# A change to a kernel

A Trainium2 kernel in raw Bass. Each change is traced through the code before it is run; then its result is given, and at the end why.

## The inputs

The reference program's inputs, by name, type and shape:

~~~text
x: float32 [12500, 128]
src: int32 [212500]
dst: int32 [212500]
edge_type_8: int32 [212500]
L0_gnn_w1: float32 [8, 128, 128]
L0_gnn_sl1: float32 [128, 128]
L0_gnn_b1: float32 [128]
L0_gnn_w2: float32 [8, 128, 128]
L0_gnn_sl2: float32 [128, 128]
L0_gnn_b2: float32 [128]
L1_gnn_W1: float32 [128, 128]
L1_gnn_b1: float32 [128]
L1_gnn_W2: float32 [128, 128]
L1_gnn_b2: float32 [128]
~~~

## The kernel

This version passes the check below. Parts that the changes do not touch are left out, as marked.

~~~python
import concourse.bass as bass
from concourse import mybir
from contextlib import ExitStack
F32 = mybir.dt.float32
I32 = mybir.dt.int32
BF16 = mybir.dt.bfloat16
U8 = mybir.dt.uint8
ALU = mybir.AluOpType
ACT = mybir.ActivationFunctionType
AX = mybir.AxisListType
P = 128
D = 128
# ... lines 13 to 16 left out
KG = 7
# ... lines 18 to 20 left out
RING = 8
PAIR = 2
PR = RING // PAIR
PT = PAIR * KG
# ... lines 25 to 29 left out
NG = NT // KG
IT = NG // RING
# ... lines 32 to 36 left out
    def of(self, h):
        return self.tiles[h - self.at * PAIR]
FULL = Part(0, [KG] * RING)
LEFT = Part(0, [min(KG, TILES - g * KG) for g in range(IT * RING, NG)])
LEFT_PARTS = [Part(0, LEFT.tiles[:PAIR]), Part(1, LEFT.tiles[PAIR:])]
ENDS = len(LEFT.pairs)
NGP = NG // PAIR
OFFS = 16
assert NT % KG == 0 and min(LEFT.tiles) > 0 and NG % PAIR == 0 and RING % PAIR == 0 and PR % BUFS == 0
assert LEFT.groups % PAIR == 0 and BUFS < ENDS < PR and PAIR == BUFS and PT <= OFFS
CH = 512
CB = CH // P
NCH = -(-N // CH)
LASTN = N - (NCH - 1) * CH
LASTB = -(-LASTN // P)
NB = (NCH - 1) * CB + LASTB
NPAD = NB * P
assert LASTB == 2
ACC = NPAD + GN
NODE_BITS = 5
NODES = 1 << NODE_BITS
COLS = GN // NODES + 1
SPOTS = COLS * NODES
DEG_COLS = NPAD // NODES
assert CH % NODES == 0 and NPAD % NODES == 0
DEG_PARTS = 4
DEG_ROWS = DEG_COLS // DEG_PARTS
assert DEG_COLS % DEG_PARTS == 0 and DEG_ROWS <= P
OWN = (UN - 2, UN - 1)
# ... lines 66 to 73 stand in the diff
HEAD = (NCH - 1) * CH
EARLY = [0, PT, PT + KG]
TURN = PR - 1
assert LEFT_PARTS[1].at + len(LEFT_PARTS[1].pairs) == TURN and max(EARLY) <= PT + KG
class Chain:
    def __init__(self, eng, sem, base):
        self.eng, self.sem, self.base, self.n = eng, sem, base, 0
    def then(self, ins):
        ins.then_inc(self.sem, 1)
        self.n += 1
        self.eng.wait_ge(self.sem, self.base + self.n)
def gate(eng, passed):
    eng.sem_inc(passed, 1)
def bc_last(ap, n):
    return ap.unsqueeze(len(ap.shape)).broadcast_to([*ap.shape, n])
def build(nc, x, src, dst, rel, w1, sl1, b1, w2, sl2, b2, gw1, gb1, gw2, gb2, out):
    with ExitStack() as top:
        def sb(name, shape, dt=F32):
            return top.enter_context(nc.sbuf_tensor(name, shape, dt))
        def scratch(name, *shape):
            return nc.dram_tensor(name, shape, F32, kind="Internal").ap()
        x1_d, part_d, h_d = (scratch(n, NPAD, D) for n in ("x1_d", "part_d", "h_d"))
        dinv_d = scratch("dinv_d", NPAD)
        own_d = nc.dram_tensor("own_d", (IT + 1, len(OWN), P), I32, kind="Internal").ap()
        c = Shared()
        c.W = [sb("w1s", [P, NREL, D]), sb("w2s", [P, NREL, D])]
        c.SL = [sb("sl1s", [P, D]), sb("sl2s", [P, D])]
        c.B = [sb("b1s", [P, 1]), sb("b2s", [P, 1])]
        c.GW = [sb("gw1s", [P, D]), sb("gw2s", [P, D])]
        c.GB = [sb("gb1s", [P, 1]), sb("gb2s", [P, D])]
# ... lines 104 to 110 left out
        c.idx = sb("idx", [P, UN], I32)
# ... lines 112 to 117 left out
        c.off_i = sb("off_i", [1, NGP, OFFS], I32)
# ... lines 119 to 125 left out
        c.acc = sb("acc", [P, ACC])
# ... lines 127 to 133 left out
        loads = [(c.W[0], w1.rearrange("r i o -> i r o")), (c.W[1], w2.rearrange("r i o -> i r o")),
                 (c.SL[0], sl1), (c.SL[1], sl2), (c.GW[0], gw1), (c.GW[1], gw2),
                 (c.B[0], b1.rearrange("(p a) -> p a", a=1)), (c.B[1], b2.rearrange("(p a) -> p a", a=1)),
                 (c.GB[0], gb1.rearrange("(p a) -> p a", a=1)), (c.GB[1], gb2.partition_broadcast(P))]
# ... lines 138 to 177 left out
class Shared:
    pass
# ... lines 180 to 182 left out
class Blocks:
    def __init__(self, nc, ctx):
        def sb(name, shape, dt=F32):
            return ctx.enter_context(nc.sbuf_tensor(f"b_{name}", shape, dt))
        self.spot = sb("spot", [P, NT])
        self.gs_low, self.gs_block, self.gb_i = sb("gs_low", [P, NG], I32), sb("gs_block", [P, NG]), sb("gb_i", [1, NG], I32)
class Early:
    BATCH = CB
    def __init__(self, nc, top, c):
# ... lines 192 to 194 left out
        self.idx, self.src, self.kept = sb("idx", [P, max(EARLY)], I32), sb("src", [P, max(EARLY)]), sb("kept", [P, max(EARLY)])
# ... lines 196 to 199 left out
        self.hots = [c.acc[:, b * w:(b + 1) * w].rearrange("p (a e) -> p a e", a=LASTB) for b in range(2)]
        self.chunk = c.acc[:, 2 * w:2 * w + LASTB * D].rearrange("p (a f) -> p a f", a=LASTB)
# ... lines 202 to 207 left out
    def of(self, g):
        tiles = range(EARLY[g.turns])
        return [tiles[t:t + self.BATCH] for t in tiles[::self.BATCH]], sum(-(-n // self.BATCH) for n in EARLY[:g.turns])
# ... lines 211 to 213 left out
    def pe(self, pe, g):
        batches, before = self.of(g)
# ... lines 216 to 224 left out
        pe.wait_ge(self.chunk_in, 16 * g.turns)
# ... lines 226 to 237 left out
    def dve(self, dve, g):
        batches, before = self.of(g)
# ... lines 240 to 250 left out
        for b, tiles in enumerate(batches):
            dve.wait_ge(self.found, before + b + 1)
            for j, t in enumerate(tiles):
# ... lines 254 to 256 left out
                ins = dve.scalar_tensor_tensor(row, row, self.kept[:, t:t + 1], self.found_ps[b % 2][:, j * P:(j + 1) * P],
                                               ALU.mult, ALU.add)
# ... lines 259 to 261 left out
    def zero(self, act, g, zeroed):
        batches, before = self.of(g)
        zero(act, self.c, self.c.acc[:, self.used:]).then_inc(zeroed, 1)
        act.wait_ge(self.fixed, before + len(batches))
        zero(act, self.c, self.c.acc[:, 0:self.used]).then_inc(zeroed, 1)
class Prologue:
    def __init__(self, nc, ctx, c, early, blocks, edges, loads):
        def sb(name, shape, dt=F32):
            return ctx.enter_context(nc.sbuf_tensor(f"p_{name}", shape, dt))
        def sem(name):
            return c.top.enter_context(nc.semaphore(f"p_{name}"))
        self.nc, self.c, self.early, self.blocks, self.edges, self.loads = nc, c, early, blocks, edges, loads
        w = NTB * P
        part = [c.acc[0:TB, i * w:(i + 1) * w] for i in range(6)]
# ... lines 276 to 278 left out
        assert 6 * w <= ACC and UN * P <= E
# ... lines 280 to 287 left out
        (self.padded, self.consts, self.ident, self.weights_in, self.early_in, self.early_turned, self.dve_cast,
         self.act_cast, self.tiles, self.turned, self.node_src_out, self.lo_hi_rel_out, self.steps, self.zeroed,
         self.ready, self.iota_in, self.own_moved) = (
            sem(n) for n in ("padded", "consts", "ident", "weights_in", "early_in", "early_turned", "dve_cast",
                             "act_cast", "tiles", "turned", "node_src_out", "lo_hi_rel_out", "steps", "zeroed",
                             "ready", "iota_in", "own_moved"))
        self.raw_in = [sem(f"raw_in{n}") for n in range(3)]
# ... lines 295 to 300 left out
        before = (NTB - 1) * TB
# ... lines 302 to 316 left out
        for to, of in self.loads:
# ... lines 318 to 339 left out
    def pe(self, pe, idx_ready):
# ... lines 341 to 362 left out
        pe.wait_ge(idx_ready, PR)
# ... lines 364 to 386 left out
    def act(self, act):
# ... lines 388 to 390 left out
        for m in range(self.BANKS):
            act.wait_ge(self.turned, m + 1)
            self.place(act.copy, c.node, 0, m).then_inc(self.node_src_out, 1)
        act.wait_ge(self.raw_in[self.REL], 48)
        act.copy(self.rawf[self.REL], self.raw[self.REL]).then_inc(self.act_cast, 1)
        act.wait_ge(self.raw_in[self.SRC], 48)
        act.copy(self.rawf[self.SRC], self.raw[self.SRC]).then_inc(self.act_cast, 1)
        for m in range(self.BANKS):
            act.wait_ge(self.turned, 4 * self.BANKS + m + 1)
            self.place(act.copy, c.src_i, 0, m).then_inc(self.node_src_out, 1)
# ... lines 401 to 403 left out
        zero(act, c, c.acc[:, :]).then_inc(self.zeroed, 1)
        act.wait_ge(self.own_moved, 48)
        act.wait_ge(self.ready, 1)
    def dve(self, dve, t, g):
# ... lines 408 to 413 left out
        dve.tensor_copy(c.idx[:, :], c.psum[self.EARLY_BANK][:, 0:UN]).then_inc(g.idx_ready, PR)
# ... lines 415 to 422 left out
        ch = Chain(dve, self.steps, 0)
# ... lines 424 to 431 left out
        for m in range(self.BANKS):
            dve.wait_ge(self.turned, 2 * self.BANKS + m + 1)
            bank, n = self.bank(m, 0)
            assert n * TB % KG == 0
# ... lines 436 to 445 left out
        node_blocks(dve, c, ch, c.glo, self.blocks)
# ... lines 447 to 451 left out
        ch.then(dve.scalar_tensor_tensor(c.key[:, :], t[1][:, :], float(NREL), c.relf[:, :], ALU.mult, ALU.add))
# ... lines 453 to 467 left out
        ch.then(dve.tensor_scalar(sp[:, 3:4], sp[:, 2:3], 1.0, None, ALU.add))
# ... lines 469 to 471 left out
        ch.then(dve.tensor_scalar(sp[:, 5:6], sp[:, 3:4], float(GN // TN), -1.0, ALU.mult, ALU.add))
        ch.then(dve.tensor_tensor(sp[:, 5:6], sp[:, 5:6], sp[:, 4:5], ALU.mult))
        ch.then(dve.tensor_scalar(sp[:, 2:3], sp[:, 5:6], 1.0, None, ALU.add))
# ... lines 475 to 480 left out
        ch.then(dve.tensor_scalar(c.rounds_i[:, :], sp[0:1, 2:4], sp[0:1, 6:7], None, ALU.add))
# ... lines 482 to 485 left out
        dve.sem_inc(self.ready, 1)
def by_group(a):
    return a[:, :].rearrange("p (g k) -> p g k", k=KG)
def zero(act, c, ap):
    return act.copy(ap, c.zeros_bf[0:ap.shape[0], 0:1].broadcast_to([*ap.shape]))
def window_columns(dve, c, ch, gs, start, t2):
    gsb = bc_last(gs[:, :], KG)
    ch.then(dve.scalar_tensor_tensor(by_group(t2), gsb, float(GN - TN), by_group(start), ALU.add, ALU.min))
    ch.then(dve.tensor_scalar(c.gs8[:, :], gs[0:1, :], float(NREL), None, ALU.mult))
    by_pair = lambda ap: ap.rearrange("o (p j) -> o p j", j=PAIR)
    ch.then(dve.scalar_tensor_tensor(
        c.off_i[:, :, 0:PT].rearrange("o p (j k) -> o p j k", k=KG),
# ... lines 498 to 508 left out
def windows(dve, c, ch, t, blocks):
    t1, t2 = t
    n = ch.n
    ch.then(dve.tensor_scalar(c.gs[:, :], c.glo[:, :], c.step_g[:, 0:1], None, ALU.add))
    if blocks:
        spot = blocks.spot
        node_blocks(dve, c, ch, c.gs, blocks)
# ... lines 516 to 518 left out
        ch.then(dve.scalar_tensor_tensor(spot[:, :], spot[:, :], 1.0, t2[:, :], ALU.add, ALU.mult))
        ch.then(dve.tensor_scalar(c.carry[:, :], c.step_t[:, :], FAR, -1.0, ALU.mult, ALU.add))
        ch.then(dve.tensor_scalar(spot[:, :], spot[:, :], c.carry[:, 0:1], None, ALU.add))
    ch.then(dve.tensor_tensor(by_group(t1), by_group(c.lo_b), bc_last(c.gs[:, :], KG), ALU.max))
    ch.then(dve.tensor_scalar(t1[:, :], t1[:, :], c.step_t[:, 0:1], None, ALU.add))
    window_columns(dve, c, ch, c.gs, t1, t2)
    ch.then(dve.tensor_tensor(t1[:, :], c.node[:, :], t1[:, :], ALU.is_ge))
    ch.then(dve.scalar_tensor_tensor(t2[:, :], t2[:, :], float(NREL), c.relf[:, :], ALU.mult, ALU.add))
    ch.then(dve.scalar_tensor_tensor(t2[:, :], t2[:, :], 1.0, t1[:, :], ALU.add, ALU.mult))
    ch.then(dve.tensor_scalar(c.key[:, :], t2[:, :], -1.0, None, ALU.add))
    ch.then(dve.tensor_scalar(c.step_t[:, :], c.step_t[:, :], float(TN), None, ALU.add))
    ch.then(dve.tensor_scalar(c.carry[:, :], c.step_t[:, :], float(GN), float(GN), ALU.is_ge, ALU.mult))
    ch.then(dve.tensor_tensor(c.step_t[:, :], c.step_t[:, :], c.carry[:, :], ALU.subtract))
    ch.then(dve.tensor_tensor(c.step_g[:, :], c.step_g[:, :], c.carry[:, :], ALU.add))
    assert ch.n - n == window_steps(blocks)
def window_steps(blocks):
    return 28 if blocks else 16
FAR = 1048576.0
class Chunk:
    def __init__(self, q, k, m, s=0, b=CB):
# ... lines 539 to 541 left out
        self.free = m + 1 - s
        self.cols = bass.ds(k * CH, self.n)
        self.blocks = bass.ds(k * CB, b)
# ... lines 545 to 574 left out
class Gathers:
    def __init__(self, nc, top, c, tag, table, which, turns, incs, then):
        def sem(name):
            return top.enter_context(nc.semaphore(f"{tag}_{name}"))
        self.c, self.table, self.which, self.incs = c, table, which, incs
        self.most = N // GN + 2 if which else 4 * (N // GN + 1) + 1
        self.turns, self.then = turns, then
        self.landed = [sem(f"landed{h}") for h in range(RING + PAIR)]
        assert [s.num - self.landed[0].num for s in self.landed] == list(range(RING + PAIR))
        self.own = [[sem(f"own{o}_{b}") for b in range(OWN_SEMS)] for o in range(len(OWN))]
        assert [s.num - self.landed[-1].num for own in self.own for s in own] == list(range(1, len(OWN) * OWN_SEMS + 1))
        self.list_in = [sem(f"list_in{o}") for o in range(len(OWN))]
        self.cleared = sem("cleared")
        self.idx_ready = sem("idx_ready")
        self.summed = sem("summed")
    def place(self, s):
        p, t = divmod(s, PT)
        return (p + self.turns * TURN) % PR * PT + t
    def start(self, pe):
        pe.sem_inc(self.summed, self.incs * PR)
    def pairs_summed(self, q, i, p):
        return q * (self.incs * NGP) + (i * (self.incs * PR) + self.incs * (p + 1))
    def cols(self, p):
        return self.c.idx[:, p * PT:(p + 1) * PT]
    def hand_over(self, act, rounds):
        act.wait_ge(self.idx_ready, rounds * ((IT + 1) * PR) + PR)
        act.sem_inc(self.then.idx_ready, PR)
    def begin(self, eng):
        if self.turns:
            eng.wait_ge(self.c.over, self.turns)
            gate(eng, self.c.passed)
    def take(self, act, p, q, i):
        act.wait_ge(self.idx_ready, (q * (IT + 1) + i - 1) * PR + p + 1)
        act.wait_ge(self.summed, self.pairs_summed(q, i, p))
        act.copy(self.cols(p), self.c.src_i[:, bass.ds(i * UN + p * PT, PT)]).then_inc(self.idx_ready, 1)
    def again(self, act, q):
        for p in range(PR):
            self.take(act, p, q + 1, 0)
    def early(self, pool, rounds, stored):
        then, tiles = self.then, EARLY[self.then.turns]
        last, free = TURN, IT
        if tiles > PT:
            last, free = 0, IT + 1
        pool.wait_ge(self.summed, rounds * (self.incs * NGP) + self.incs * (free * PR + last + 1 - NGP))
        pool.wait_ge(stored, rounds * NCH)
        gate(pool, self.c.passed)
        for t in range(tiles):
            pool.indirect_dma_start(
                out=self.c.rows[:, then.place(t), :], out_offset=None, in_=then.table[0:HEAD, :],
                in_offset=bass.IndirectOffsetOnAxis(ap=self.c.early.idx[:, t:t + 1], axis=0)
            ).then_inc(then.landed[t // KG], 16)
    def run(self, pool, ready, stored):
        def iteration(q, i, part, skip=0, first=False):
            for p in part.pairs:
                if (p + 1) * PT <= skip:
                    continue
                pool.wait_ge(self.idx_ready, (q * (IT + 1) + i) * PR + p + 1)
                gate(pool, self.c.passed)
                for h in range(p * PAIR, (p + 1) * PAIR):
                    for k in range(part.of(h)):
                        s, slot = h * KG + k, h if k < halves(part, h) else RING + h % PAIR
                        if s < skip or (part is FULL and s in (OWN[:BY_ACT] if first else OWN)):
                            continue
                        pool.indirect_dma_start(
                            out=self.c.rows[:, self.place(s), :], out_offset=None, in_=self.table[:, :],
                            in_offset=bass.IndirectOffsetOnAxis(ap=self.c.idx[:, s:s + 1], axis=0)
                        ).then_inc(self.landed[slot], 16)
        def one_round(q, skip=0):
# ... lines 643 to 647 left out
        pool.sem_inc(self.cleared, 1)
        for own in self.own[BY_ACT]:
            pool.sem_inc(own, 1)
        one_round(0, EARLY[self.turns])
# ... lines 652 to 655 left out
        with pool.If(rounds > 1):
            with pool.Fori(1, rounds) as q:
                pool.wait_ge(self.summed, q * (self.incs * NGP) + self.incs * PR)
# ... lines 659 to 661 left out
                pool.sem_clear(range(self.landed[0].num, self.own[-1][-1].num + 1))
                pool.sem_inc(self.cleared, 1)
                for own in self.own[BY_ACT]:
                    pool.sem_inc(own, 1)
                one_round(q)
        pool.end_ifs()
        if self.then is not None:
            self.early(pool, rounds, stored)
    def fetch_list(self, eng, o, i):
        eng.dma_start(self.c.list_i[o][0:1, :], self.c.own_d[bass.ds(i, 1), o, :]).then_inc(self.list_in[o], 16)
    def own_free(self, eng, o, q, i):
        eng.wait_ge(self.summed, self.pairs_summed(q, i, OWN[o] // PT))
# ... lines 674 to 677 left out
    def load_own(self, nc, eng, o, lists):
        c = self.c
        to, table = c.rows[:, self.place(OWN[o]), :].bitcast(U8), self.table.bitcast(U8).rearrange("n b -> (n b)")
        for first in [n * LIST for n in lists]:
            _, starts = nc.values_load_multi_w_load_instructions(
                c.list_i[o][0:1, first:first + LIST], engines=bass.OrderedEngineSet([eng.engine]),
                min_val=0, max_val=(N - 1) * ROW, skip_runtime_bounds_check_because="nodes of the graph")
            for row, start in enumerate(starts, first):
                eng.dma_start(to[row:row + 1, :], table[bass.ds(start, ROW)].unsqueeze(0)
                              ).then_inc(self.own[o][row // (P // OWN_SEMS)], 16)
    def wait_rows(self, pe, part, h, i, k):
        tiles, half = part.of(h), halves(part, h)
        assert OWN == (UN - 2, UN - 1)
        if part is FULL and h == RING - 1:
# ... lines 692 to 696 left out
            if by == BY_SYNC:
                for own in self.own[by]:
                    pe.wait_ge(own, i * rows + rows)
            elif by == BY_ACT:
                for own in self.own[by]:
                    pe.wait_ge(own, i * rows + 1)
# ... lines 703 to 706 left out
def relational_sum(nc, ctx, c, tag, g, W, tail, prologue, early):
    def sb(name, shape, dt=F32):
        return ctx.enter_context(nc.sbuf_tensor(f"{tag}_{name}", shape, dt))
    def sem(name):
        return c.top.enter_context(nc.semaphore(f"{tag}_{name}"))
    most, summed = g.most, g.summed
    S = sb("S", [P, BUFS, PT, TK])
# ... lines 714 to 717 left out
    hot = sb("hot", [P, BUFS, PT, SPOTS], BF16) if counts else None
    placed = sb("placed", [P, BUFS, PAIR, SPOTS], BF16) if counts else None
    hot_ready = sem("hot_ready")
    agg_out = sem("agg_out")
    mixed = sem("mixed")
    added = sem("added")
    counted = sem("counted")
    tallied = sem("tallied")
    steps, table_steps = sem("steps"), sem("table_steps")
    zeroed, zeros = prologue.zeroed if prologue else sem("zeroed"), 2
    agg_ps, mix_ps, cnt_ps = c.psum[0:2], c.psum[2], c.psum[5][0:NODES, 0:PAIR * COLS]
    NIT = IT + ENDS
    blocks = prologue and prologue.blocks
    def sync(sync):
# ... lines 732 to 738 left out
        sync.sem_inc(c.over, 1)
    def scalar(act):
# ... lines 741 to 747 left out
        with act.Fori(0, rounds) as q:
# ... lines 749 to 751 left out
            by_chunk(act, c, q, iteration, tail.act_early, tail.act_late)
            g.list_there(act, BY_ACT, q, IT)
# ... lines 754 to 756 left out
    def gpsimd(pool):
        if prologue:
            prologue.pool(pool)
        g.run(pool, prologue and prologue.ready, tail.stored)
    def tensor(pe):
        g.begin(pe)
        g.start(pe)
        pe.sem_inc(mixed, 1)
# ... lines 765 to 770 left out
        with pe.Fori(0, rounds) as q:
            pe.wait_ge(hot_ready, q * NGP + 1)
            pe.wait_ge(g.cleared, q + 1)
            gate(pe, c.passed)
            def iteration(i, part):
                n = pe.snap(q * NG + i * RING)
                np = pe.snap(q * NGP + i * PR)
# ... lines 778 to 784 left out
                for p in part.pairs:
                    pb = p % BUFS
                    _, offs = nc.values_load_multi_w_load_instructions(
                        c.off_i[0:1, bass.ds(i * PR + p, 1), :], engines=bass.OrderedEngineSet([pe.engine]),
                        min_val=0, max_val=(GN - TN) * NREL, skip_runtime_bounds_check_because="clamped on the chip")
                    for j in range(PAIR):
# ... lines 791 to 811 left out
                        mm.then_inc(summed, 1)
# ... lines 813 to 817 left out
    def vector(dve):
        g.begin(dve)
        dve.sem_inc(added, 1)
        dve.sem_inc(agg_out, BUFS)
        dve.sem_inc(tallied, 1)
# ... lines 823 to 834 left out
        def one_hot(p, q, i, ch):
            b = p % BUFS
            at = bass.ds(i * UN + p * PT, PT)
            dve.wait_ge(summed, g.pairs_summed(q, i, p - BUFS + PR))
            if counts:
                ch.then(dve.tensor_tensor(hot[:, b, :, :], spots.unsqueeze(1).broadcast_to([P, PT, SPOTS]),
                                          bc_last(blocks.spot[:, at], SPOTS), ALU.is_equal))
                with nc.allow_low_precision("counts of at most KG"):
                    dve.tensor_reduce(placed[:, b, :, :], hot[:, b, :, :].rearrange("p (j k) n -> p j n k", k=KG), AX.X,
                                      ALU.add)
            dve.tensor_tensor(S[:, b, :, :], c.iota[:, :].unsqueeze(1).broadcast_to([P, PT, TK]),
# ... lines 846 to 848 left out
        def ahead(part, p):
            return part is FULL or p + BUFS < ENDS
        def part_steps(part):
            adds = part.groups - 1 if part is FULL else len(part.pairs) * (PAIR - 1)
            return (len(part.pairs) + sum(ahead(part, p) for p in part.pairs) if counts else 0) + adds
        left_steps = [part_steps(part) for part in LEFT_PARTS]
        round_steps = first_steps + IT * part_steps(FULL) + sum(left_steps)
        with dve.Fori(0, rounds) as q:
            with dve.If(rounds > 1):
                windows(dve, c, Chain(dve, table_steps, q * window_steps(blocks) + 2), t, blocks)
                gate(dve, c.passed)
            dve.end_ifs()
            ch = Chain(dve, steps, q * round_steps)
# ... lines 862 to 865 left out
            def iteration(i, part):
                np = dve.snap(q * NGP + i * PR)
                before = left_steps[0] if part is LEFT_PARTS[1] else 0
                ch = Chain(dve, steps, q * round_steps + (i * part_steps(FULL) + (first_steps + before)))
# ... lines 870 to 875 left out
                def add(at, starts):
                    dve.wait_ge(mixed, q * NIT + i + (at + 2))
                    for j, start in enumerate(starts):
                        window = c.acc[:, bass.ds(start, GN)]
                        ins = dve.tensor_tensor(window, window, mix_ps[:, j * GN:(j + 1) * GN], ALU.add)
# ... lines 881 to 883 left out
                    dve.wait_ge(added, q * NIT + i + (at + 2))
                blocks_at = load(blocks.gb_i, DEG_COLS) if counts else None
                starts = load(c.gs_i, NPAD) if part is not FULL else None
                n = dve.snap(q * NG + i * RING)
                dve.wait_ge(mixed, q * NIT + i + 1)
                for p in part.pairs:
                    first = (p - part.at) * PAIR
                    for h in range(p * PAIR, (p + 1) * PAIR):
                        dve.wait_ge(summed, n + (h + 1 + RING))
                        dve.tensor_copy(agg[:, h, :, :], agg_ps[h % BUFS][:, :].rearrange("p (n r) -> p n r", r=NREL)
                                        ).then_inc(agg_out, 1)
                    if counts:
                        dve.wait_ge(counted, np + (p + 1))
                        for j in range(PAIR):
                            window = c.found[:, bass.ds(blocks_at[first + j], COLS)]
                            ins = dve.tensor_tensor(window, window, cnt_ps[:, j * COLS:(j + 1) * COLS], ALU.add)
                            if j < PAIR - 1:
                                ch.then(ins)
                        ins.then_inc(tallied, 1)
                    if ahead(part, p):
                        one_hot((p + BUFS) % PR, q, i + (p + BUFS) // PR, ch)
                    if part is not FULL:
                        add(p, starts[first:first + PAIR])
                if part is FULL:
                    add(0, load(c.gs_i, NPAD))
                gate(dve, c.passed)
                assert ch.n == part_steps(part)
            by_chunk(dve, c, q, iteration, tail.dve_early, tail.dve_late)
# ... lines 912 to 931 stand in the diff
    def sb(name, shape, dt=F32):
        return ctx.enter_context(nc.sbuf_tensor(f"{tag}_{name}", shape, dt))
    def sem(name):
        return c.top.enter_context(nc.semaphore(f"{tag}_{name}"))
    most, summed = g.most, g.summed
    S = sb("S", [P, BUFS, PT, GN])
    hot_ready = sem("hot_ready")
    added = sem("added")
    steps, table_steps, zeroed = sem("steps"), sem("table_steps"), sem("zeroed")
    sum_ps = c.psum[0:2]
    def sync(sync):
        g.begin(sync)
        early.sync(sync, g)
        tail.start_sync(sync)
        rows_and_chunks(nc, sync, c, g, tail, rounds_of(sync, c, 1, most))
    def scalar(act):
        g.begin(act)
        early.zero(act, g, zeroed)
        rounds = rounds_of(act, c, 1, most)
        with act.Fori(0, rounds) as q:
            def iteration(i, part):
                if part is FULL:
                    indices_and_own(nc, act, g, q, i)
            by_chunk(act, c, q, iteration, tail.act_early, tail.act_late)
            g.list_there(act, BY_ACT, q, IT)
            g.again(act, q)
        tail.end_act(act, rounds)
    def gpsimd(pool):
        g.run(pool, None, None)
    def tensor(pe):
# ... lines 962 to 965 left out
        with pe.Fori(0, rounds) as q:
            pe.wait_ge(g.cleared, q + 1)
            gate(pe, c.passed)
            def iteration(i, part):
                np = pe.snap(q * NGP + i * PR)
                for p in part.pairs:
# ... lines 972 to 981 left out
                    mm.then_inc(summed, 1)
            by_chunk(pe, c, q, iteration, tail.pe_early, tail.pe_late)
    def vector(dve):
        g.begin(dve)
        dve.sem_inc(added, BUFS)
# ... lines 987 to 991 left out
        def one_hot(p, q, i):
            dve.wait_ge(summed, g.pairs_summed(q, i, p - BUFS + PR))
            dve.tensor_tensor(
                S[:, p % BUFS, :, :], c.iota[:, 0:GN].unsqueeze(1).broadcast_to([P, PT, GN]),
                bc_last(c.key[:, bass.ds(i * UN + p * PT, PT)], GN), ALU.is_equal).then_inc(hot_ready, 1)
        per_table = 4
        with dve.Fori(0, rounds) as q:
            ch = Chain(dve, table_steps, q * per_table + 1)
            ch.then(dve.tensor_scalar(c.gs[:, :], c.glo[:, :], c.step_g[:, 0:1], None, ALU.add))
            ch.then(dve.tensor_scalar(c.gs_i[:, :], c.gs[0:1, :], float(NPAD), None, ALU.min))
            ch.then(dve.tensor_tensor(by_group(c.key), by_group(c.node), bc_last(c.gs[:, :], KG), ALU.subtract))
            ch.then(dve.tensor_scalar(c.step_g[:, :], c.step_g[:, :], float(GN), None, ALU.add))
            assert ch.n == per_table
# ... lines 1005 to 1008 left out
            def iteration(i, part):
                np = dve.snap(q * NGP + i * PR)
                ch = Chain(dve, steps, np * (PAIR - 1) + part.at * (PAIR - 1))
# ... lines 1012 to 1014 left out
                for p in part.pairs:
                    dve.wait_ge(summed, np + (p + 1 + PR))
                    for j in range(PAIR):
                        window = c.acc[:, bass.ds(starts[(p - part.at) * PAIR + j], GN)]
                        ins = dve.tensor_tensor(window, window, sum_ps[p % BUFS][:, j * GN:(j + 1) * GN], ALU.add)
# ... lines 1020 to 1023 left out
                    if part is FULL or p + BUFS < ENDS:
                        one_hot((p + BUFS) % PR, q, i + (p + BUFS) // PR)
                gate(dve, c.passed)
            by_chunk(dve, c, q, iteration, tail.dve_early, tail.dve_late)
        tail.end_dve(dve)
    return Programs(sync, scalar, gpsimd, tensor, vector)
def rows(table, ch):
    return table[ch.cols, :].rearrange("(p a) f -> p a f", a=ch.b)
def rows_of_all(table, tile, ch):
    if not ch.last:
        return rows(table, ch), tile[:, :, :]
    assert LASTN % LASTB == 0
# ... lines 1036 to 1038 left out
        of, to = rows_of_all(table, to, ch)
# ... lines 1040 to 1042 left out
def rows_in(ch, tables=1):
    return (ch.i + 1) * (16 * tables)
def rows_and_chunks(nc, sync, c, g, tail, rounds):
    with sync.Fori(0, rounds) as q:
        def reach(k):
            def rows_of(i, part):
                g.fetch_list(sync, BY_SYNC, i)
                g.own_free(sync, BY_SYNC, q, i)
                g.load_own(nc, sync, BY_SYNC, range(LISTS))
# ... lines 1052 to 1071 left out
        for ch in two:
            tail.load_late(sync, ch)
        finish(Chunk(q, NCH - 3, q * NCH + (NCH - 3)))
        for ch in two:
            finish(ch)
def blocks(ap):
    return ap.rearrange("p (a f) -> p a f", f=D)
# ... lines 1079 to 1092 left out
class Sets:
# ... lines 1094 to 1101 left out
    def sb(self, name, shape):
        return self.ctx.enter_context(self.nc.sbuf_tensor(f"{self.tag}_{name}", shape, F32))
    def sem(self, name):
        return self.c.top.enter_context(self.nc.semaphore(f"{self.tag}_{name}"))
    def sems(self, name):
        return [self.sem(f"{name}{s}") for s in range(2)]
class Tail1:
    def __init__(self, nc, ctx, c, x, x1_d):
        new = Sets(nc, c, ctx, "d1")
        self.c, self.x, self.x1_d = c, x, x1_d
        self.xr, self.yr = new.by_rows("xr"), new.by_rows("yr")
        self.xT = self.pre = new.by_cols("xT")
        self.x_in = new.sems("x_in")
        (self.x_turned, self.xT_done, self.selfed, self.pre_done, self.y_turned, self.y_done,
         self.out, self.stored, self.zeroed) = (
            new.sem(n) for n in ("x_turned", "xT_done", "selfed", "pre_done", "y_turned", "y_done",
                                 "out", "stored", "zeroed"))
        last = c.psum[7][:, 0:LASTB * P]
        self.PT = self.PS = [c.psum[6], last]
        self.PO = [c.psum[4], last]
    def start_sync(self, sync):
        sync.sem_inc(self.x_turned, 1)
        sync.sem_inc(self.stored, 1)
        sync.wait_ge(self.zeroed, 1)
    def load_early(self, sync, ch):
        sync.wait_ge(self.x_turned, ch.free)
        load_rows(sync, self.xr[ch.s], self.x, ch, self.x_in[ch.s])
    def load_late(self, sync, ch):
        pass
    def store(self, sync, ch):
        sync.wait_ge(self.y_done, ch.m + 2)
        sync.dma_start(rows(self.x1_d, ch), self.yr[ch.s][:, :, :]).then_inc(self.out, 16)
    def settle(self, sync, ch):
        sync.wait_ge(self.out, ch.m * 16 + 16)
        sync.sem_inc(self.stored, 1)
    def pe_early(self, pe, chunks):
        for ch in chunks:
            pe.wait_ge(self.x_in[ch.s], rows_in(ch))
            turn_rows(pe, ch, self.PT[ch.s], self.xr[ch.s], self.c.ident).then_inc(self.x_turned, 1)
        for ch in chunks:
            pe.wait_ge(self.xT_done, ch.m + 1)
            pe.matmul(self.PS[ch.s][:, :], self.c.SL[0][:, :], self.xT[ch.s][:, :], start=True, stop=True
                      ).then_inc(self.selfed, 1)
    def pe_late(self, pe, chunks, ahead):
        for ch in chunks:
            pe.wait_ge(self.pre_done, ch.m + 1)
            pe.wait_ge(self.y_done, ch.free)
# ... lines 1149 to 1178 stand in the diff
    def __init__(self, nc, ctx, c, x, x1_d, part_d, h_d, dinv_d):
        new = Sets(nc, c, ctx, "d2")
        self.c, self.x, self.x1_d, self.part_d, self.h_d, self.dinv_d = c, x, x1_d, part_d, h_d, dinv_d
        self.x1r, self.xr, self.rr, self.zr, self.zb, self.pr, self.hr = (
            new.by_rows(n) for n in ("x1r", "xr", "rr", "zr", "zb", "pr", "hr"))
        self.xT, self.pre, self.zT, self.fT = (new.by_cols(n) for n in ("xT", "pre", "zT", "fT"))
        self.st, self.mv = new.per_row("st", 6), new.per_row("mv", 2)
        self.sd, self.rstd = new.per_row("sd", 1), new.per_row("rstd", 1)
        self.x1_in, self.x_in = new.sems("x1_in"), new.sems("x_in")
        (self.x_turned, self.xT_done, self.selfed, self.pre_done, self.yzf_turned,
         self.res_done, self.var_done, self.sd_done, self.z_done, self.zf_copied, self.fv_mm,
         self.h_done, self.p_done, self.out, self.stored, self.steps, self.zeroed) = (
            new.sem(n) for n in ("x_turned", "xT_done", "selfed", "pre_done", "yzf_turned",
                                 "res_done", "var_done", "sd_done", "z_done", "zf_copied", "fv_mm",
                                 "h_done", "p_done", "out", "stored", "steps", "zeroed"))
        self.degs_turned, self.degs, self.roots, self.dinv_moved = (
            new.sem(n) for n in ("degs_turned", "degs", "roots", "dinv_moved"))
        self.PD = c.psum[7][0:DEG_ROWS, LASTB * P:LASTB * P + DEG_PARTS * NODES]
        last = c.psum[7][:, 0:LASTB * P]
        self.PT = self.PS = [c.psum[6], last]
        self.PO = self.PF = self.PV = [c.psum[4], last]
        self.PZ = self.PH = [c.psum[5], c.psum[5][:, 0:LASTB * P]]
    def start_sync(self, sync):
        sync.sem_inc(self.x_turned, 1)
        sync.sem_inc(self.res_done, 1)
        sync.sem_inc(self.stored, 1)
        sync.wait_ge(self.degs, 2)
        sync.dma_start(self.dinv_d.rearrange("(b c i) -> c b i", b=DEG_PARTS, i=NODES), self.c.deg[:, :, :]
# ... lines 1207 to 1214 left out
    def load_early(self, sync, ch):
        sync.wait_ge(self.x_turned, ch.free)
        load_rows(sync, self.x1r[ch.s], self.x1_d, ch, self.x1_in[ch.s])
    def load_late(self, sync, ch):
        sync.wait_ge(self.res_done, ch.free)
# ... lines 1220 to 1225 left out
    def settle(self, sync, ch):
        sync.wait_ge(self.out, ch.m * 32 + 32)
        sync.sem_inc(self.stored, 1)
    def pe_early(self, pe, chunks):
        c = self.c
        for ch in chunks:
            pe.wait_ge(self.x1_in[ch.s], rows_in(ch))
            turn_rows(pe, ch, self.PT[ch.s], self.x1r[ch.s], c.ident).then_inc(self.x_turned, 1)
        for ch in chunks:
            pe.wait_ge(self.xT_done, ch.m + 1)
            pe.matmul(self.PS[ch.s][:, :], c.SL[1][:, :], self.xT[ch.s][:, :], start=True, stop=True
                      ).then_inc(self.selfed, 1)
    def pe_late(self, pe, chunks, ahead):
        c = self.c
        for ch in chunks:
            pe.wait_ge(self.pre_done, ch.m + 1)
            pe.wait_ge(self.p_done, ch.free)
            turn_nodes(pe, ch, self.PO[ch.s], self.pre[ch.s], c.ident).then_inc(self.yzf_turned, 1)
        self.pe_early(pe, ahead)
        for ch in chunks:
            pe.wait_ge(self.z_done, ch.m + 1)
            turn_within(pe, ch, self.PZ[ch.s], self.zr[ch.s], c.ident).then_inc(self.yzf_turned, 1)
        for ch in chunks:
            pe.wait_ge(self.zf_copied, ch.m * 2 + 1)
            pe.matmul(self.PF[ch.s][:, :], c.GW[0][:, :], self.zT[ch.s][:, :], start=True, stop=True
                      ).then_inc(self.fv_mm, 1)
        for ch in chunks:
            pe.wait_ge(self.zf_copied, ch.m * 2 + 2)
            for a in range(ch.b):
                mm = pe.transpose(self.PH[ch.s][:, a * P:(a + 1) * P], self.fT[ch.s][:, a * P:(a + 1) * P], c.ident[:, :])
            mm.then_inc(self.yzf_turned, 1)
            for a in range(ch.b):
                mm = pe.matmul(self.PV[ch.s][:, a * D:(a + 1) * D], self.fT[ch.s][:, a * P:(a + 1) * P], c.GW[1][:, :],
# ... lines 1259 to 1280 stand in the diff
            mm = pe.transpose(self.PD[:, b * NODES:(b + 1) * NODES], c.found[:, b * DEG_ROWS:(b + 1) * DEG_ROWS],
                              c.ident[0:NODES, 0:NODES])
        mm.then_inc(self.degs_turned, 1)
    def start_act(self, act):
        act.wait_ge(self.degs, 1)
        act.activation(self.c.deg[:, :, :], self.c.deg[:, :, :], ACT.Sqrt).then_inc(self.roots, 1)
    def end_act(self, act, rounds):
        pass
    def start_dve(self, dve):
        dve.sem_inc(self.p_done, 1)
        dve.wait_ge(self.degs_turned, 1)
        dve.tensor_scalar(self.c.deg[:, :, :], self.PD.rearrange("p (b i) -> p b i", i=NODES), 1.0, None, ALU.max
                          ).then_inc(self.degs, 1)
        dve.wait_ge(self.roots, 1)
# ... lines 1295 to 1301 stand in the diff
            dve.wait_ge(self.selfed, ch.m + 1)
            dve.scalar_tensor_tensor(self.pre[ch.s][:, :], self.PS[ch.s][:, :], c.B[1][:, 0:1], c.acc[:, ch.cols],
                                     ALU.add, ALU.add).then_inc(self.pre_done, 1)
        for ch in chunks:
            dve.wait_ge(self.yzf_turned, ch.m * 3 + 1)
# ... lines 1307 to 1312 stand in the diff
            stats(dve, steps, c.passed, self.rr[ch.s], self.st[ch.s], self.mv[ch.s], ch.b)
            dve.sem_inc(self.var_done, 1)
        for ch in chunks:
            dve.wait_ge(self.sd_done, ch.m + 1)
            steps.then(dve.reciprocal(self.rstd[ch.s][:, :, :], self.sd[ch.s][:, :, :]))
            normed(dve, steps, self.rr[ch.s], self.mv[ch.s], self.rstd[ch.s], self.zr[ch.s], ch.b)
            dve.sem_inc(self.z_done, 1)
# ... lines 1320 to 1325 stand in the diff
            dve.wait_ge(self.stored, ch.free)
            dve.tensor_tensor(self.hr[ch.s][:, :, :], blocks(self.PH[ch.s][:, :]), bc_last(c.dinv[:, ch.blocks], D),
                              ALU.mult).then_inc(self.h_done, 1)
        for ch in chunks:
            dve.wait_ge(self.fv_mm, ch.m * 2 + 2)
            dve.tensor_tensor(self.pr[ch.s][:, :, :], blocks(self.PV[ch.s][:, :]), self.zb[ch.s][:, :, :], ALU.add
                              ).then_inc(self.p_done, 1)
        assert steps.n == 5 * len(chunks)
    def end_dve(self, dve):
        pass
class Tail3:
    def __init__(self, nc, ctx, c, part_d, out):
        new = Sets(nc, c, ctx, "d3")
        self.c, self.part_d, self.result = c, part_d, out
        self.pr, self.ag, self.rr, self.o = (new.by_rows(n) for n in ("pr", "ag", "rr", "o"))
        self.aT = new.by_cols("aT")
# ... lines 1342 to 1349 stand in the diff
        sync.sem_inc(self.stored, 1)
    def load_early(self, sync, ch):
        pass
    def load_late(self, sync, ch):
        sync.wait_ge(self.r_done, ch.free)
        load_rows(sync, self.pr[ch.s], self.part_d, ch, self.in_[ch.s])
    def store(self, sync, ch):
        sync.wait_ge(self.o_done, ch.m + 1)
        o = self.o[ch.s]
        to, of = rows_of_all(self.result, o, ch)
        sync.dma_start(to, of).then_inc(self.out, 16)
    def settle(self, sync, ch):
        sync.wait_ge(self.out, ch.m * 16 + 16)
        sync.sem_inc(self.stored, 1)
    def pe_early(self, pe, chunks):
        pass
    def pe_late(self, pe, chunks, ahead):
        c = self.c
        for ch in chunks:
            pe.wait_ge(self.aT_done, ch.m + 1)
            pe.wait_ge(self.r_done, ch.free)
            for a in range(ch.b):
                mm = pe.matmul(self.PV[ch.s][:, a * D:(a + 1) * D], self.aT[ch.s][:, every(ch, a)], c.GW[1][:, :],
                               start=True, stop=True)
            mm.then_inc(self.v_mm, 1)
    def act_early(self, act, chunks):
# ... lines 1376 to 1384 stand in the diff
    def end_act(self, act, rounds):
        pass
    def start_dve(self, dve):
        pass
    def dve_early(self, dve, chunks):
# ... lines 1390 to 1396 stand in the diff
            steps.then(dve.tensor_tensor(self.ag[ch.s][:, :, :], blocks(self.PV[ch.s][:, :]),
                                         bc_last(c.dinv[:, ch.blocks], D), ALU.mult))
            dve.wait_ge(self.in_[ch.s], rows_in(ch))
            dve.tensor_tensor(self.rr[ch.s][:, :, :], self.pr[ch.s][:, :, :], self.ag[ch.s][:, :, :], ALU.subtract
                              ).then_inc(self.r_done, 1)
        for ch in chunks:
            dve.wait_ge(self.r_done, ch.m + 2)
            stats(dve, steps, c.passed, self.rr[ch.s], self.st[ch.s], self.mv[ch.s], ch.b)
            dve.sem_inc(self.var_done, 1)
        for ch in chunks:
            dve.wait_ge(self.sd_done, ch.m + 1)
            steps.then(dve.reciprocal(self.rstd[ch.s][:, :, :], self.sd[ch.s][:, :, :]))
            dve.wait_ge(self.stored, ch.free)
            normed(dve, steps, self.rr[ch.s], self.mv[ch.s], self.rstd[ch.s], self.o[ch.s], ch.b)
            dve.sem_inc(self.o_done, 1)
        assert steps.n == 5 * len(chunks)
    def end_dve(self, dve):
        pass
def stats(dve, steps, passed, r, st, mv, b):
    for a in range(b):
        ins = dve.bn_stats(st[:, a, :], r[:, a, :])
    steps.then(ins)
    gate(dve, passed)
    for a in range(b):
        ins = dve.bn_aggr(mv[:, a, :], st[:, a, :])
    steps.then(ins)
def normed(dve, steps, r, mv, rstd, z, b):
    for a in range(b):
        ins = dve.tensor_scalar(z[:, a, :], r[:, a, :], mv[:, a, 0:1], rstd[:, a, :], ALU.subtract, ALU.mult)
    steps.then(ins)
# ... lines 1427 to 1443 left out
~~~

## The check

Each version is built for the chip and then run in the instruction-level simulator with its race detector on. The run must end, and the outputs must be finite and agree with the reference within bounds. A version can fail by a data race, a semaphore race, a deadlock, NaN or inf, wrong values, a read of memory that it has not written, or a refusal by the build. The simulator fills memory that was never written with NaN and refuses most reads of bytes that still belong to an earlier tile.

## Change 1, to the kernel above

~~~diff
--- before.py
+++ after.py
@@ -66,8 +66,7 @@
 BY_SYNC, BY_ACT = range(2)
 LIST = 16
 LISTS = P // LIST
-AT_ONCE = 3
-assert LISTS == AT_ONCE + 1 + 4
+AT_ONCE = (3, 3, 1)
 OWN_SEMS = 2
 ROW = 4 * D
 IOTA_BANK = 3
@@ -912,20 +911,22 @@
         tail.end_dve(dve)
     return Programs(sync, scalar, gpsimd, tensor, vector)
 def indices_and_own(nc, act, g, q, i):
+    at_once = AT_ONCE[g.turns]
+    own = range(at_once, LISTS)
     with act.If(i > 0):
-        g.load_own(nc, act, BY_ACT, [AT_ONCE])
+        g.load_own(nc, act, BY_ACT, own[:-4])
     act.end_ifs()
     for p in range(PR):
         g.take(act, p, q, i + 1)
         if p < PR // 2:
             with act.If(i > 0):
-                g.load_own(nc, act, BY_ACT, [AT_ONCE + 1 + 2 * p, AT_ONCE + 2 + 2 * p])
+                g.load_own(nc, act, BY_ACT, own[-4:][2 * p:2 * p + 2])
             act.end_ifs()
         if p == PR // 2:
             g.fetch_list(act, BY_ACT, i + 1)
     with act.If(i < IT - 1):
         g.own_free(act, BY_ACT, q, i + 1)
-        g.load_own(nc, act, BY_ACT, range(AT_ONCE))
+        g.load_own(nc, act, BY_ACT, range(at_once))
     act.end_ifs()
 def plain_sum(nc, ctx, c, g, tail, early):
     tag = "r3"
@@ -1149,30 +1150,33 @@
             turn_nodes(pe, ch, self.PO[ch.s], self.pre[ch.s], self.c.ident).then_inc(self.y_turned, 1)
         self.pe_early(pe, ahead)
     def act_early(self, act, chunks):
-        for ch in chunks:
-            act.wait_ge(self.x_turned, ch.m + 2)
-            act.copy(self.xT[ch.s][:, :], self.PT[ch.s][:, :]).then_inc(self.xT_done, 1)
+        pass
     def act_late(self, act, chunks, ahead):
-        for ch in chunks:
-            act.wait_ge(self.y_turned, ch.m + 1)
-            act.wait_ge(self.stored, ch.free)
-            act.activation(self.yr[ch.s][:, :, :], blocks(self.PO[ch.s][:, :]), ACT.Relu).then_inc(self.y_done, 1)
-        self.act_early(act, ahead)
+        pass
     def start_act(self, act):
-        act.sem_inc(self.y_done, 1)
+        pass
     def start_pe(self, pe):
         pass
     def end_act(self, act, rounds):
         pass
     def start_dve(self, dve):
+        dve.sem_inc(self.y_done, 1)
         dve.memset(self.xr[1][:, :, :], 0.0).then_inc(self.zeroed, 1)
     def dve_early(self, dve, chunks):
-        pass
+        for ch in chunks:
+            dve.wait_ge(self.x_turned, ch.m + 2)
+            dve.tensor_copy(self.xT[ch.s][:, :], self.PT[ch.s][:, :]).then_inc(self.xT_done, 1)
     def dve_late(self, dve, chunks, ahead):
         for ch in chunks:
             dve.wait_ge(self.selfed, ch.m + 1)
             dve.scalar_tensor_tensor(self.pre[ch.s][:, :], self.PS[ch.s][:, :], self.c.B[0][:, 0:1],
                                      self.c.acc[:, ch.cols], ALU.add, ALU.add).then_inc(self.pre_done, 1)
+        for ch in chunks:
+            dve.wait_ge(self.y_turned, ch.m + 1)
+            dve.wait_ge(self.stored, ch.free)
+            dve.tensor_scalar(self.yr[ch.s][:, :, :], blocks(self.PO[ch.s][:, :]), 0.0, None, ALU.max
+                              ).then_inc(self.y_done, 1)
+        self.dve_early(dve, ahead)
     def end_dve(self, dve):
         pass
 class Tail2:
@@ -1259,22 +1263,12 @@
                                start=True, stop=True)
             mm.then_inc(self.fv_mm, 1)
     def act_early(self, act, chunks):
-        for ch in chunks:
-            act.wait_ge(self.x_turned, ch.m + 2)
-            act.copy(self.xT[ch.s][:, :], self.PT[ch.s][:, :]).then_inc(self.xT_done, 1)
+        pass
     def act_late(self, act, chunks, ahead):
-        self.act_early(act, ahead)
         for ch in chunks:
             act.wait_ge(self.var_done, ch.m + 1)
             act.activation(self.sd[ch.s][:, :, :], self.mv[ch.s][:, :, 1:2], ACT.Sqrt, bias=self.c.eps[:, 0:1]
                            ).then_inc(self.sd_done, 1)
-        for ch in chunks:
-            act.wait_ge(self.yzf_turned, ch.m * 3 + 2)
-            act.copy(self.zT[ch.s][:, :], self.PZ[ch.s][:, :]).then_inc(self.zf_copied, 1)
-        for ch in chunks:
-            act.wait_ge(self.fv_mm, ch.m * 2 + 1)
-            act.activation(self.fT[ch.s][:, :], self.PF[ch.s][:, :], ACT.Relu, bias=self.c.GB[0][:, 0:1]
-                           ).then_inc(self.zf_copied, 1)
     def start_pe(self, pe):
         c = self.c
         for b in range(DEG_PARTS):
@@ -1295,7 +1289,9 @@
         dve.reciprocal(self.c.deg[:, :, :], self.c.deg[:, :, :]).then_inc(self.degs, 1)
         dve.memset(self.xr[1][:, :, :], 0.0).then_inc(self.zeroed, 1)
     def dve_early(self, dve, chunks):
-        pass
+        for ch in chunks:
+            dve.wait_ge(self.x_turned, ch.m + 2)
+            dve.tensor_copy(self.xT[ch.s][:, :], self.PT[ch.s][:, :]).then_inc(self.xT_done, 1)
     def dve_late(self, dve, chunks, ahead):
         c = self.c
         for ch in chunks:
@@ -1307,6 +1303,7 @@
             dve.wait_ge(self.x_in[ch.s], rows_in(ch))
             dve.scalar_tensor_tensor(self.rr[ch.s][:, :, :], blocks(self.PO[ch.s][:, :]), 0.0, self.xr[ch.s][:, :, :],
                                      ALU.max, ALU.add).then_inc(self.res_done, 1)
+        self.dve_early(dve, ahead)
         steps = Chain(dve, self.steps, chunks[0].m * 5)
         for ch in chunks:
             dve.wait_ge(self.res_done, ch.m + 2)
@@ -1320,6 +1317,13 @@
         for ch in chunks:
             steps.then(dve.tensor_tensor(self.zb[ch.s][:, :, :], self.zr[ch.s][:, :, :],
                                          c.GB[1][:, :].unsqueeze(1).broadcast_to([P, ch.b, D]), ALU.add))
+        for ch in chunks:
+            dve.wait_ge(self.yzf_turned, ch.m * 3 + 2)
+            dve.tensor_copy(self.zT[ch.s][:, :], self.PZ[ch.s][:, :]).then_inc(self.zf_copied, 1)
+        for ch in chunks:
+            dve.wait_ge(self.fv_mm, ch.m * 2 + 1)
+            dve.tensor_scalar(self.fT[ch.s][:, :], self.PF[ch.s][:, :], c.GB[0][:, 0:1], 0.0, ALU.add, ALU.max
+                              ).then_inc(self.zf_copied, 1)
         for ch in chunks:
             dve.wait_ge(self.yzf_turned, ch.m * 3 + 3)
             dve.wait_ge(self.dinv_moved, 48)
@@ -1342,8 +1346,8 @@
         self.st, self.mv = new.per_row("st", 6), new.per_row("mv", 2)
         self.sd, self.rstd = new.per_row("sd", 1), new.per_row("rstd", 1)
         self.in_ = new.sems("in")
-        (self.whole, self.aT_done, self.v_mm, self.r_done, self.var_done, self.sd_done, self.o_done, self.out, self.stored, self.steps) = (
-            new.sem(n) for n in ("whole", "aT_done", "v_mm", "r_done", "var_done", "sd_done", "o_done", "out", "stored", "steps"))
+        (self.aT_done, self.v_mm, self.r_done, self.var_done, self.sd_done, self.o_done, self.out, self.stored, self.steps) = (
+            new.sem(n) for n in ("aT_done", "v_mm", "r_done", "var_done", "sd_done", "o_done", "out", "stored", "steps"))
         self.PV = [c.psum[4], c.psum[6][:, 0:LASTB * P]]
     def start_sync(self, sync):
         sync.sem_inc(self.r_done, 1)
@@ -1376,9 +1380,6 @@
         pass
     def act_late(self, act, chunks, ahead):
         for ch in chunks:
-            act.wait_ge(self.whole, ch.m + 1)
-            act.copy(self.aT[ch.s][:, :], self.c.acc[:, ch.cols]).then_inc(self.aT_done, 1)
-        for ch in chunks:
             act.wait_ge(self.var_done, ch.m + 1)
             act.activation(self.sd[ch.s][:, :, :], self.mv[ch.s][:, :, 1:2], ACT.Sqrt, bias=self.c.eps[:, 0:1]
                            ).then_inc(self.sd_done, 1)
@@ -1390,7 +1391,8 @@
         pass
     def dve_late(self, dve, chunks, ahead):
         c = self.c
-        dve.sem_inc(self.whole, len(chunks))
+        for ch in chunks:
+            dve.tensor_copy(self.aT[ch.s][:, :], c.acc[:, ch.cols]).then_inc(self.aT_done, 1)
         steps = Chain(dve, self.steps, chunks[0].m * 5)
         for ch in chunks:
             dve.wait_ge(self.v_mm, ch.m + 1)
~~~

### Trace

1. Hunks in order.
- Constants: `AT_ONCE` becomes `(3, 3, 1)`; an assert goes.
- `indices_and_own`: the list split comes from `own = range(at_once, LISTS)`; touches `list_i`, `c.rows`, `own` semaphores.
- Tail1: xT copy (banks 6, 7), Relu into `yr` (banks 4, 7) and the first `y_done` increment move from ACT to DVE.
- Tail2 ACT: loses the copies of xT and zT and the Relu into fT; keeps Sqrt.
- Tail2 DVE: gains xT in `dve_early`, an ahead call after `res_done`, and zT (bank 5) and fT (banks 4, 7) after zb.
- Tail3: semaphore `whole` goes; the aT copy from `c.acc` moves to DVE.

2. List split. P = 128 and LIST = 16 give LISTS = 8, PR = 4. For turns 0 and 1, `own` is 3..7: `own[:-4]` is [3], p = 0 takes [4, 5], p = 1 takes [6, 7]. For turns 2, `own` is 1..7: [1, 2, 3], then [4, 5], [6, 7], with [0] issued in the preceding call. Each call set covers 0..7 once. `EARLY[self.turns]` has three entries too, so the index fits.

3. Can the lists moved to the next call read a replaced `list_i`? `fetch_list(act, BY_ACT, i + 1)` runs at p = 2, after the loads at the head, p = 0 and p = 1. The rows they overwrite were freed by `own_free(act, BY_ACT, q, i + 1)` in the previous call, on the same ACT stream. The row-to-semaphore map `row // (P // OWN_SEMS)` is unchanged: lists 0 to 3 on one, 4 to 7 on the other. Every row still increments once per iteration, so the PE totals hold.

4. Tail1, first chunk, m = 0, s = 0. DVE waits `x_turned >= 2`: one from `start_sync`, one from the PE transpose. It copies bank 6 to xT and increments `xT_done`. PE waits 1 and writes PS in bank 6, then increments `selfed`. DVE writes pre, which is the same buffer as xT, only after `selfed >= 1`. PE waits `pre_done >= 1` and `y_done >= 1`, now supplied by `dve.sem_inc(self.y_done, 1)`. PE transposes into bank 4; DVE waits `y_turned >= 1` and `stored >= 1`, and writes `yr`, making `y_done` 2. Sync's `store` waits m + 2 = 2. The values meet.

5. Since xT and pre alias, does the ahead copy overwrite pre under PE? `self.dve_early(dve, ahead)` follows the waits on `y_turned`, whose increment completes the reads of pre. A middle trip m = 5, s = 0 waits `y_turned >= 6`, then `x_turned >= 8` for m = 6. The last chunk of set 1 uses bank 7 for PT, PS and PO, chained by `xT_done`, `selfed`, `pre_done` and `y_turned` as before.

6. Does DVE waiting on `stored` make a loop with sync? `stored` for chunk m needs the preceding stores settled; those need earlier `y_done` increments only. Sync also waits in `own_free` for sums of an earlier iteration, and those need one-hots DVE issues before this late call. The body of `reach` is left out, so its interleaving is not fully visible. Tail2's DVE already waits `stored >= ch.free` in the same `by_chunk` position under the same `rows_and_chunks`, which is evidence about this order, not only analogy.

7. Tail2, trip m. DVE waits `selfed`, writes pre, waits `yzf_turned >= 3m + 1`, makes rr, then waits `x_turned` for the ahead chunk. PE after its first transpose runs `pe_early(ahead)`: it transposes, waits `xT_done` and does the matmul, and only then waits `z_done`. DVE supplies `xT_done` before z. The orders match, so no cycle. xT's previous reader is covered by `selfed >= m + 1` at the head of the same call.

8. Tail2 later half. z finishes, zb is made, DVE waits 3m + 2 and copies PZ to zT: `zf_copied` 2m + 1. PE writes PF in bank 4, after DVE read PO for rr; `fv_mm` reaches 2m + 1. DVE makes fT: 2m + 2. PE then writes PH into bank 5, already copied, and PV into bank 4, already read by the fT instruction. `yzf_turned` 3m + 3 and `fv_mm` 2m + 2 follow. With m = 0 the values are 2, 1, 1, 2, 3, 2. The previous chunk's readers of zT and fT ended before its `fv_mm` wait of 2m + 2 on DVE.

9. Arithmetic and operands. `tensor_scalar(... GB[0], 0.0, ALU.add, ALU.max)` is max(x + b, 0), the old Relu with bias. Each moved instruction has at most one PSUM tensor input, which the Trainium skill's PSUM page allows, and writes SBUF. GB[0] comes in the same `loads` list as B and GB[1], which DVE already reads; the lines that wait on `weights_in` are left out. `Chain` counts stay 5 per chunk, since none of the new instructions uses it.

10. Tail3: is `c.acc` complete when DVE copies it? The VectorE page says DRAIN does not make a same-engine read-after-write safe. The wait on the adds would be in the omitted lines 1020 to 1023. The old `dve.sem_inc(self.whole, ...)` is a bare sequencer increment; it released an ACT read of the same columns, so the adds had to be waited for before it. That point is exactly where the copy now stands. aT's previous PE reader is closed by the previous call's `v_mm` wait.

11. Removed waits let ACT run further ahead. It stays bounded by `take`, which waits on `summed`, and by `own_free`. At the second layer's start it waits `c.over`; sync reaches that after stores gated by `y_done`, which follows DVE's last read of acc. All printed uses of `whole` disappear together.

12. Forecast: no fault follows from the printed lines. The riskiest new access is Tail3's DVE read of `c.acc`, closed by the ordering that the old `whole` increment required; the residual risks are the hidden `by_chunk` and sync order. A pass is expected.

Verdict before the run: it passes the check (chance of passing: 84 in 100).

### Result

The version failed with a data race.

~~~text
RaceCondition: Single-core race (core 0)
WRITE(idx) without proper synchronization with prior op READ(idx) that updates r1_landed0 to 3264, but this WRITE only waited on r1_landed0 >= 3248.
Prior Instruction I-11240 :  PL DMACopy out=[dt.float32@rows_set:[[7168, 128], [1, 128]]] in=[dt.float32@in_x_dram_set:[[128, 12500], [1, 128]], dt.int32@idx_set:[[56, 128], [1, 1]], R[Pool_last_index_11238]] queue=qPoolDynamic mode=Copy oob_is_err=True cce_op=AluOpType.bypass single_packet=False ant_dge_precooked=False  update:S[r1_landed0]+=16
Current Instruction I-7464 : ACT TensorCopy wait:S[r1_summed]>=R[Activation_tmp_7461] out=[dt.int32@idx_set:[[56, 128], [1, 14]]] in=[dt.int32@src_i_set:[[1722, 128], [1, 14]]]  update:S[r1_idx_ready]++1
~~~

## Trying a fix

The read is a Pool gather whose increment takes `r1_landed0` to 3264 = 16 * 204; the ACT write is ordered only after 3248 = 16 * 203. Widths 56 and 1722 likely mean `UN` = 56 and `src_i` of `NT + UN`, so `NT` = 1666, `NG` = 238, `IT` = 29, `NGP` = 119, `ENDS` = 3. Then 203 = 29 * 7 and the read is the first LEFT gather. `again` calls `take(act, 0, q + 1, 0)`, whose `pairs_summed` gives 240 at q = 0. `start` supplied 8 of that, so 116 = 29 * 4 pairs are summed, all FULL; pair p of LEFT is one further. Formerly ACT waited `y_turned` in Tail1's `act_late`, behind the whole acc. The change emptied it with `pass`; step 11's bound misses this. `again` must wait for the round's last pair itself, which serves every tail and keeps the copies on DVE.

~~~diff
--- before.py
+++ after.py
@@ -608,4 +608,5 @@
         act.copy(self.cols(p), self.c.src_i[:, bass.ds(i * UN + p * PT, PT)]).then_inc(self.idx_ready, 1)
     def again(self, act, q):
+        act.wait_ge(self.summed, self.pairs_summed(q + 1, 0, PR - 1))
         for p in range(PR):
             self.take(act, p, q + 1, 0)
~~~

The wait equals `incs * PR` plus all sums of the round, exactly what Pool awaits before its next round, so it can be reached. The sums follow the landing of every gather that read idx. No deadlock shows: LEFT indices were handed out by `take` at `IT`, and ACT's tail work precedes `again`. Tail2 and Tail3 still wait `var_done`. The residual risk is another order that Tail1's ACT waits supplied in left-out lines. Chance of passing: 83 in 100.

The patched version passed the check.

The run confirms that `again` lacked order against the round's last gathers; the patched version was not run on a chip. The patch cures the fault and keeps the copies on DVE. It gives up the overlap of the first refills with the last leftover sums, since p = 0 needs one leftover pair only. "Formerly ACT waited" behind the whole acc rests on `by_chunk`, which is left out, as is the relational ACT end behind "ACT's tail work precedes `again`".

## Why change 1 failed

The wait in `take` assumes that the same columns were last used PR pairs earlier. A round ends with ENDS < PR leftover pairs, so at the round boundary it is one pair short. The rule comes from the code's counts. Before the change, Tail1's `y_turned` wait on ACT very likely held it back. A chip could be harmed too: a late Pool gather would take the next round's node numbers. The Trainium skill's overview calls such unsynchronised access a real hazard.

The trace in hindsight. Step 11 went wrong: "It stays bounded by `take`, which waits on `summed`". The removed waits were named, but the wait left over was never counted at the round boundary. No step visited `again`, which in the printed `plain_sum` directly follows `by_chunk` and `list_there` on ACT. Step 12 is false for the same reason: "no fault follows from the printed lines", although `take`, `again`, `pairs_summed` and the assert on `ENDS` are all printed. The call of `again` in the relational layers is not printed; the message shows its copy into `idx`.

With NGP = IT * PR + ENDS and `ENDS < PR`, the wait falls short for every p below `ENDS`, whatever the exact sizes. The last p has no leftover pair, and its wait was long enough. The `idx_ready` wait in `take` counts only earlier writes of `idx`, so it orders no Pool read.

The semaphore values in steps 4, 5 and 8 recount correctly. Step 10 inferred the order of the `c.acc` adds from the old code; the passing run of the patched version does not contradict it.

To carry over. When waits move off an engine that also refills a shared index buffer, recount its remaining waits at the round boundary, where the last part is shorter than the ring, against the last reader of each slot.
